# Two-layer graph convolution with source-row gathers, edge weights and node normalisation

A Trainium2 kernel in raw Bass, and a series of changes to it. Each change is traced through the code, then its result is given.

The kernel runs two edge layers over 103125 edges, cut into 116 groups of seven 128-edge tiles, with four groups to an iteration and 29 iterations to a pass. Source rows reach `g` by indirect DMAs from GpSimd, by row DMAs from the SP and ACT queues and, for picked tiles (those in `PICKS` in the second layer), by matching. In the second layer ACT casts node ids into `early_named` (PSUM) and `late_named` (SBUF), DVE compares them with `node_id_sb` into a `match` buffer, PE multiplies that buffer with `split` into a bank of `w_ps`, and DVE's `join` adds the two halves into `g`. PE then aggregates each group into `sums`, and DVE transposes and accumulates the result. Explicit semaphores order the engines: there `match_done`, `found` and `found_copied` rise by `NP` per iteration `f`, while `named_cast`, `late_cast` and `named_read` rise by one.

## The inputs

The reference program's inputs, by name, type and shape:

~~~text
x: float32 [3125, 160]
src: int32 [103125]
dst: int32 [103125]
edge_attr_4: float32 [103125, 4]
edge_attr_64: float32 [103125, 64]
node_vec1: float32 [3125, 1]
L0_gnn_lin1_ws: float32 [64, 64]
L0_gnn_lin1_wv: float32 [32, 32]
L0_gnn_fc_w1: float32 [64, 64]
L0_gnn_fc_w2: float32 [64, 224]
L0_gnn_sc_ws: float32 [64, 96]
L0_gnn_sc_wv: float32 [32, 32]
L0_gnn_lin2_ws: float32 [96, 96]
L0_gnn_lin2_wv: float32 [128, 32]
L1_gnn_W1: float32 [64, 64]
L1_gnn_W2: float32 [32, 64]
L1_gnn_W3: float32 [64, 32]
L1_gnn_W4: float32 [32, 32]
L1_gnn_W5: float32 [32, 32]
L1_gnn_Ws: float32 [64, 64]
L1_gnn_Wv: float32 [32, 32]
~~~

## The kernel

This version passes the check below. Parts that the changes do not touch are left out, as marked.

~~~python
import numpy as np
from contextlib import ExitStack
import concourse.bass as bass
from concourse import mybir
F32 = mybir.dt.float32
I32 = mybir.dt.int32
F32R = mybir.dt.float32r
ALU = mybir.AluOpType
ACT = mybir.ActivationFunctionType
AXX = mybir.AxisListType.X
RMAX = bass.bass_isa.ReduceOp.max
P = 128
N = 3125
E = 103125
NT = -(-N // P)
NPAD = NT * P
S_CH, V_CH = 64, 32
VC = 3 * V_CH
D = S_CH + VC
W_N = 2 * S_CH + 3 * V_CH
S_OUT = 96
PRE = S_OUT + VC
TILES = 7
CHUNKS = ((0, 4), (4, 7))
GROUP = TILES * P
UNROLL = 4
GROUPS = -(-E // GROUP)
ITERS = GROUPS // UNROLL
assert GROUPS == ITERS * UNROLL
E_PAD = GROUPS * GROUP
REAL = -(-E // P) - (GROUPS - 1) * TILES
SHORT = tuple(tuple(u == UNROLL - 1 and REAL <= a for a, b in CHUNKS) for u in range(UNROLL))
TOP, LOW = (0, 1, 4, 5), (2, 3, 6)
HID = len(TOP) * P
HALVES = 2
PAIR = UNROLL // HALVES
WIN = 32
ACC_W = NPAD + WIN
EPS = 1e-5
BLOCKS = 14
MSG = BLOCKS * WIN
AT_W1, AT_W2, AT_W3, AT_W4, AT_W5 = (12, 13), (2, 4), (9, 10, 11), (5, 8, 1), (0, 3, 6)
PLANE_AT = ((9, 1), (2, 1), (0, 2), (0, 1))
SUM_N = (D, D)
PLANES = tuple(n // WIN for n in SUM_N)
S_ALL, V_ALL = S_OUT + S_CH, 2 * VC
assert S_OUT == VC
ROWS = (S_OUT, D // 2)
PLANES_OF = (((1, 3, 4), tuple(range(PLANES[0]))), (tuple(range(PLANES[1])),) * 2)
BATCH = 5
ROOT_AT = (2, 7, 12, 17)
ROOTS = (0, 18, NT)
BY_ACT = 12
PIECES = ((0, 2), (BY_ACT, 15), (2, 5), (15, 18), (5, 8), (18, 22), (8, BY_ACT), (22, NT))
THIRD = 3
PICKED0 = 2
PICKS = ((0, 6), (1, 6), (2, 6), (3, 5))
MATCH_OF = (0, 1, 2, 1)
BANK_OF = (0, 1, 2, 3)
NP = len(PICKS)
EARLY = NP - 1
LAST_OF = [max((k for k in range(i) if MATCH_OF[k] == MATCH_OF[i]), default=max(k for k in range(NP) if MATCH_OF[k] == MATCH_OF[i]) - NP) - i for i in range(NP)]
PICK_ROWS = (1, NP)
PERIOD = 3
LEAD = ITERS % PERIOD
PERIODS = ITERS // PERIOD
assert LEAD == PERIOD - 1
ROW_TILES = (2, 2)
PARTS = (48, 48, 32)
SHARES = ((12,) * 8 + (12, 12, 8, 0),) * 2
AT_ONCE = 12
assert all(sum(n) == P for n in (PARTS, *SHARES))
RAW = TILES + CHUNKS[0][1]
RAW_SLOTS = 4
RAW_SETS = ((0, 4), (4, 8), (8, RAW))
HEAD_PIECES = ((0, 5), (5, 10), (10, 15), (15, 20), (20, 23), (23, NT))
LOAD_CHECK = "a transfer with a computed address is checked against the table's end"
def build(nc, x, node_vec, x_node, src_idx, src_rows0, src_rows1, src_by_row, node_id, dst_idx, edge_sh, edge_feat, ident, iota, lin_sc, lin_sc_scale,
          fc1, fc2, big0, big0_scale, l1_pair, l1_pair_scale, l1_out, l1_out_scale, out):
    table = [nc.dram_tensor(f"node_table_{l}", (NPAD, D), F32, kind="Internal").ap() for l in range(2)]
    first_rows = nc.dram_tensor("first_rows", (P, RAW * D), F32, kind="Internal").ap()
# ... lines 82 to 85 left out
    with ctx:
        def sb(name, shape, dt=F32):
            return ctx.enter_context(nc.sbuf_tensor(name, shape, dt))
        def ps(name, shape):
            return ctx.enter_context(nc.psum_tensor(name, shape, F32))
        def sem(name):
            return ctx.enter_context(nc.semaphore(name))
        arena_at = -(-nc.sbuf_base // 32) * 32
        ARENA = 2 * HID + 2 * TILES * MSG + HALVES * PAIR * HID + 2 * ACC_W
        arena = sb("arena", [P, ARENA])
        def arena_part(a, n):
            assert a + n <= ARENA
            return arena[:, a:a + n]
        AT_FEAT = 2 * HID + 2 * TILES * MSG
        AT_ACC0 = AT_FEAT + HALVES * PAIR * HID
        work = arena_part(0, AT_FEAT)
        feat = arena_part(AT_FEAT, HALVES * PAIR * HID).rearrange("p (h c) -> p h c", h=HALVES)
        acc0_all = arena_part(AT_ACC0, 2 * ACC_W).rearrange("p (r n) -> p r n", r=2)
        acc0 = acc0_all[0:ROWS[0], :, :]
        acc1 = sb("acc1", [P, 2, ACC_W])
        acc = (acc0, acc1[0:ROWS[1], :, :])
        hT = acc1[:, :, 0:NPAD]
        X = sb("X", [P, NT, D])
        H_at = -(-nc.sbuf_base // 32) * 32
        H = sb("H", [P, NT, D])
# ... lines 111 to 154 left out
        lin_sb = sb("lin_sb", [S_OUT, 2, UNROLL * WIN])
        hid = work[:, 0:2 * HID].rearrange("p (b c) -> p b c", b=2)
        prod = work[:, 2 * HID:].rearrange("p (b t c) -> p b t c", b=2, t=TILES)
        by_tile = lambda row: row.rearrange("p (t e) -> p t e", e=P)
        match0 = by_tile(acc1[:, 1, 0:NPAD])
        SPLIT = NT * 2 * D
        assert SPLIT + 2 * NPAD <= ARENA and NPAD <= NT * D
        split = nc.alloc_sbuf_tensor_at("split", [P, NT, 2 * D], F32R, offset=arena_at)
        match = [nc.alloc_sbuf_tensor_at(f"match{b}", [P, NT, P], F32R, offset=at)
                 for b, at in enumerate((arena_at + 4 * SPLIT, arena_at + 4 * (SPLIT + NPAD), H_at))]
        raw = prod[:, 1, :, :].rearrange("p t c -> p (t c)")[:, 0:RAW * (D + 1)].rearrange("p (t c) -> p t c", c=D + 1)
        rawT = work[:, 0:2 * HID].rearrange("p (s c n) -> p s c n", c=2, n=P)
        blank = prod[:, 0, :, :].rearrange("p t c -> p (t c)")[:, 0:HID]
        big0_k = prod[:, 0, :, :].rearrange("p t c -> p (t c)")[:, 0:PLANES[0] * PRE].rearrange("p (m c) -> p m c", c=PRE)
        w_ps = ps("w_ps", [P, 2, 4, 256])
        banks = w_ps[:].rearrange("p h t c -> p (h t c)").rearrange("p (b c) -> p b c", c=512)
        hid_ps = ps("hid_ps", [P, HID])
        sums = ps("sums", [P, 2, 512])
        mixed = ps("mixed", [P, 512])
        hot = mixed[:, 0:TILES * WIN].rearrange("p (t n) -> p t n", n=WIN)
        steps = mixed[:, TILES * WIN:(TILES + 1) * WIN]
        wanted = mixed[:, 512 - P:512]
        early_named = hid_ps[:, 0:EARLY * P].rearrange("p (i e) -> p i e", e=P)
        late_named = arena_part(SPLIT + 2 * NPAD, P)
        wanted_of = [early_named[:, i, :] for i in range(EARLY)] + [late_named]
        assert len(wanted_of) == NP and EARLY * P <= HID
        BANKS = 4
        CHUNK_N = [slice(c, min(c + 512, NPAD)) for c in range(0, NPAD, 512)]
        batches = [range(b, b + BATCH) for b in range(0, NT, BATCH)]
        x_in = [sem(f"x_in{b}") for b in range(len(batches))]
        dst_in = sem("dst_in")
        lin_in = sem("lin_in")
        a_in = sem("a_in")
        src_in = sem("src_in")
        src_seen = sem("src_seen")
        src_first = sem("src_first")
        blank_set = sem("blank_set")
        blank_used = sem("blank_used")
        raw_in = [sem(f"raw_in{h}") for h in range(len(RAW_SETS))]
        raw_step = sem("raw_step")
        raw_root = sem("raw_root")
# ... lines 196 to 266 left out
        def load_feat(sp, chunk, h):
            sp.dma_start(feat[:, h, :], edge_feat[bass.ds(chunk, 1), :, :].rearrange("a p c -> (a p) c")).then_inc(feat_in[h], 16)
        def load_named(sp, layer, it):
            n = PICK_ROWS[layer]
            sp.dma_start(named[:, 0:n, :].rearrange("p u e -> p (u e)"),
                         (src_rows0, src_rows1)[layer][bass.ds(it, 1), :].to_broadcast([P, n * P])).then_inc(named_in[layer], 16)
# ... lines 273 to 280 left out
        def root(act, tiles, n, var_done, root_done):
            at = slice(tiles[0], tiles[-1] + 1)
            act.wait_ge(var_done, n + 1)
            nc.scalar.activation(rstd[:, at], mean_var[:, at, 1], ACT.Sqrt, bias=eps_col[:, 0:1]).then_inc(root_done, 1)
        def invert(dve, tiles, n, root_done, half_done, ready):
            at = slice(tiles[0], tiles[-1] + 1)
            dve.wait_ge(root_done, n + 1)
            nc.vector.reciprocal(rstd[:, at], rstd[:, at]).then_inc(half_done, 1)
            dve.wait_ge(half_done, n + 1)
            nc.vector.scalar_tensor_tensor(out=shift[:, at], in0=mean_var[:, at, 0], scalar=-1.0, in1=rstd[:, at],
                                           op0=ALU.mult, op1=ALU.mult).then_inc(ready, 1)
        def normalise(t, ready):
            nc.scalar.activation(H[:, t, :], X[:, t, :], ACT.Relu, scale=rstd[:, t:t + 1], bias=shift[:, t:t + 1]).then_inc(ready, 1)
        class Steps:
            def __init__(self, dve, done):
                self.dve, self.done, self.n = dve, done, 0
            def __call__(self, ins):
                self.n += 1
                ins.then_inc(self.done, 1)
                self.dve.wait_ge(self.done, self.n)
# ... lines 301 to 327 left out
        def gpsimd_head(pool):
            def raw_rows(h):
                for i in range(*RAW_SETS[h]):
                    nc.gpsimd.indirect_dma_start(
                        out=raw[:, i, :], out_offset=None, in_=x_node,
                        in_offset=bass.IndirectOffsetOnAxis(ap=src[:, i:i + 1], axis=0),
                    ).then_inc(raw_in[h], 16)
            nc.gpsimd.memset(blank, 0.0).then_inc(blank_set, 1)
            nc.gpsimd.memset(acc0[:, :, NPAD:ACC_W], 0.0).then_inc(pad_clear, 1)
            nc.gpsimd.memset(pool_sb[:], 0.0).then_inc(pool_set, 1)
            pool.wait_ge(pool_set, 1)
# ... lines 339 to 367 left out
        def turn_out(act, t):
            act.wait_ge(hT_turned, t + 1)
            nc.scalar.activation(hT[:, :, t * P:(t + 1) * P], sums[:, t % 2, 0:2 * P].rearrange("p (c n) -> p c n", c=2),
                                 ACT.Copy).then_inc(hT_ready, 1)
        def vector_head(dve):
            then = Steps(dve, setup_step)
            by_group = dst[:].rearrange("p (g t) -> p g t", t=TILES)
            def rows(tiles):
                for t in tiles:
                    dve.wait_ge(lin_done, t + 1)
                    nc.vector.tensor_scalar(H[:, t, :], banks[:, t % BANKS, 0:D], a_col[:, t:t + 1], None,
                                            ALU.mult).then_inc(rows_ready, 1)
            def spread_batch(b):
                dve.wait_ge(x_in[b], 16)
                spread(dve, batches[b], b, stats_step, var_step)
            def invert_batch(b):
                invert(dve, batches[b], b, root_done, norm_step, norm_ready)
# ... lines 385 to 434 left out
        def raw_shift(dve, h):
            dve.wait_ge(raw_step, 2 * h + 2)
            for i in range(*RAW_SETS[h]):
                nc.vector.tensor_scalar(raw[:, i, 0:D], raw[:, i, 0:D], raw_var[:, i, 0:1], 0.0,
                                        ALU.subtract, ALU.max).then_inc(raw_ready, 1)
# ... lines 440 to 450 left out
        def windows(then):
            wide = [P, GROUPS, TILES]
            then(nc.vector.tensor_tensor(rel[:].rearrange("p (g t) -> p g t", t=TILES),
                                         dst[:].rearrange("p (g t) -> p g t", t=TILES),
                                         first[:].unsqueeze(2).to_broadcast(wide), ALU.subtract))
            then(nc.vector.tensor_copy(place[:], first[0:1, :]))
            then(nc.vector.tensor_copy(place_i[:], place[:]))
# ... lines 458 to 471 left out
        def vector_self(dve):
# ... lines 473 to 476 left out
            nc.vector.tensor_tensor(big0_sb[:], big0_sb[:], big0_k, ALU.mult).then_inc(big0_ready, 1)
            dve.wait_ge(sc_ready[0], len(CHUNK_N))
            dve.wait_ge(pad_clear, 1)
            dve.wait_ge(edges_in, 48)
            dve.wait_ge(turns_set, 1)
        def scalar_self(act):
            for i in range(RAW):
# ... lines 484 to 490 left out
                nc.scalar.activation(rawT[:, i % RAW_SLOTS, :, :], sums[:, i % 2, 0:2 * P].rearrange("p (c n) -> p c n", c=2),
                                     ACT.Copy).then_inc(rawT_ready, 1)
            for j, at in enumerate(CHUNK_N):
                act.wait_ge(sc_done[0], j + 1)
                nc.scalar.activation(acc0[:, 0, at], sums[0:S_OUT, 0, 0:at.stop - at.start], ACT.Copy).then_inc(sc_ready[0], 1)
            nc.scalar.activation(warm[:], zero[:], ACT.Silu)
            act.wait_ge(turns_set, 1)
        def tensor_self(pe):
# ... lines 499 to 521 left out
            for r in range(2):
                pe.wait_ge(sc_ready[r], len(CHUNK_N))
            pe.wait_ge(turns_set, 1)
            pe.wait_ge(first_ready, RAW)
            pe.wait_ge(edges_in, 48)
        def tensor_head(pe):
            pe.wait_ge(blank_set, 1)
            for i in range(5):
                last = nc.tensor.matmul(hid_ps[:], blank[:, 0:P], blank, start=True, stop=True)
            last.then_inc(blank_used, 1)
            pe.wait_ge(lin_ready, 1)
# ... lines 533 to 552 left out
        def edge_layer(layer):
            L = f"l{layer}_"
# ... lines 555 to 558 left out
            lin_out = lin_sb[0:rows_of, :, :]
            gathered = [[sem(L + f"gathered{u}{h}") for h in range(len(CHUNKS))] for u in range(UNROLL)]
            hid_done = sem(L + "hid_done")
            silu_done = sem(L + "silu_done")
# ... lines 563 to 565 left out
            sel_done = sem(L + "sel_done")
            agg_done = sem(L + "agg_done")
            turn_done = sem(L + "turn_done")
            lin2_done = sem(L + "lin2_done")
            lin2_copied = sem(L + "lin2_copied")
            acc_done = sem(L + "acc_done")
            gather_begun = sem(L + "gather_begun")
            pass_left = sem(L + "pass_left")
            named_read = sem(L + "named_read")
            row_landed = [sem(L + f"row_landed{i}") for i in range(2)]
            named_cast = sem(L + "named_cast")
            late_cast = sem(L + "late_cast")
            match_done = sem(L + "match_done")
            found = sem(L + "found")
            found_copied = sem(L + "found_copied")
            pass_of = {}
            def picks_at(o, s, ahead):
                u, nxt = (o + ahead) % UNROLL, (o + ahead) // UNROLL
                if s is not None and s + ahead >= GROUPS:
                    return []
                return [(i, nxt) for i in range(NP) if PICKS[i][0] == u]
            def exists(i, s):
                return s is None or s < GROUPS and PICKS[i][1] < tiles_of(s)
            def fetched(s):
                return s is None or UNROLL <= s < GROUPS - UNROLL
            found_at = sums[:, 0, 256:256 + D]
            def tiles_of(s):
                return REAL if s == GROUPS - 1 else TILES
            def passes(eng):
                total = eng.value_load(turns_i[0:1, 2:3], min_val=1, max_val=-(-N // WIN))
                return eng.Fori(0, total)
            def pass_over(eng, r):
                end = eng.snap(GROUPS * r + GROUPS)
                eng.wait_ge(acc_done, end)
                eng.sem_inc(pass_left, 1)
# ... lines 601 to 621 left out
            def slot(p, u, j):
                if u == UNROLL - 1 and j >= CHUNKS[1][0] and 0 <= p < ROW_TILES[layer]:
                    n = j - CHUNKS[1][0]
                    return (UNROLL * TILES - 3 + 2 * n) if p == 0 else (UNROLL * TILES - 2 + n)
                return u * TILES + j
            def by_row_at(p, u, j):
                return j == TILES - 1 and u == UNROLL - 1 and 0 <= p < ROW_TILES[layer]
            def load_by_row(eng, i, k):
                eng.dma_start(by_row[i][:], src_by_row[bass.ds((PERIODS + 1) * i + k, 1), :]).then_inc(by_row_in[layer][i], 16)
            def fetch_rows(eng, which, i, a, b):
                to = slot(i, UNROLL - 1, TILES - 1)
                for c in range(a, b, AT_ONCE):
                    d = min(c + AT_ONCE, b)
                    _, nodes = nc.values_load_multi_w_load_instructions(by_row[i][0:1, c:d], engines=(which,), min_val=0, max_val=N - 1,
                                                                        skip_runtime_bounds_check_because=LOAD_CHECK)
                    for k, node in zip(range(c, d), nodes):
                        eng.dma_start(g[k:k + 1, to, :], table[layer][bass.ds(node, 1), :]).then_inc(row_landed[i], 16)
            def begin_rows(eng, i, f, e, again):
                if again:
                    eng.wait_ge(prod_done if own_weights else agg_done, eng.snap((2 if own_weights else 1) * UNROLL * f))
                eng.wait_ge(by_row_in[layer][i], eng.snap(16 * e + 16))
                eng.sem_inc(pass_left, 1)
            def sync(sp):
                if not own_weights:
                    load_named(sp, layer, 0)
                load_by_row(sp, 0, 0)
                with passes(sp) as r:
                    q = sp.snap(ITERS * r)
                    sp.wait_ge((rows_out, rows1_out)[layer], 16 * (len(HEAD_PIECES), len(pieces))[layer])
                    sp.sem_inc(pass_left, 1)
                    e = sp.snap(PERIODS * r)
# ... lines 653 to 659 left out
                    for it in range(PERIOD * PERIODS, ITERS):
                        f = sp.snap(q + it)
                        more_rows(sp, f, it)
                        if it == ITERS - 1:
                            if own_weights:
# ... lines 665 to 671 left out
                    end = sp.snap(16 * f + 32)
                    if own_weights:
                        for h in range(HALVES):
                            sp.wait_ge(feat_in[h], end)
                    sp.wait_ge(named_in[layer], end)
                    rows_end(sp, 0, r)
            def rows_end(eng, i, r):
                eng.wait_ge(by_row_in[layer][i], eng.snap(16 * PERIODS * r + 16 * (PERIODS + 1)))
                eng.sem_inc(pass_left, 1)
            def sync_turn(sp, f, it, part, e, k):
                a, b = sum(PARTS[:part]), sum(PARTS[:part + 1])
                some = a + (b - a) // 4
                if not own_weights:
                    more_rows(sp, f, it)
                if part == 0:
                    begin_rows(sp, 0, f, e, not isinstance(k, int))
                fetch_rows(sp, mybir.EngineType.SP, 0, a, some)
                if own_weights:
                    more_rows(sp, f, it)
                more_feat(sp, f, it, 0)
                fetch_rows(sp, mybir.EngineType.SP, 0, some, b)
                more_feat(sp, f, it, 1)
                if part == PERIOD - 1:
                    load_by_row(sp, 0, k + 1)
            def more_feat(sp, f, it, h):
                if own_weights:
                    used = sp.snap(UNROLL * f + (h + 1) * PAIR)
                    sp.wait_ge(hid_done, used)
                    if isinstance(it, int):
                        load_feat(sp, (HALVES * it + HALVES + h) % (HALVES * ITERS), h)
                    else:
                        load_feat(sp, sp.snap(HALVES * it + (HALVES + h)), h)
            def more_rows(sp, f, it):
                sp.wait_ge(named_read, sp.snap(f + 1))
                load_named(sp, layer, (it + 1) % ITERS if isinstance(it, int) else sp.snap(it + 1))
            def wait_gathered(eng, f, it, u, h):
                ours = 16 * (CHUNKS[h][1] - CHUNKS[h][0])
                brought = own_weights and u * TILES + CHUNKS[h][1] <= RAW
                if brought and isinstance(it, int) and it == 0:
                    eng.wait_ge(first_ready, u * TILES + CHUNKS[h][1])
                    eng.wait_ge(first_back, eng.snap(pass_of[eng] + 1))
                    return
                turns = eng.snap((ITERS - 1) * pass_of[eng] + it) if SHORT[u][h] or brought else f
                eng.wait_ge(gathered[u][h], ours * turns + (0 if brought else ours))
            def gpsimd(pool):
                def gather(f, it, u):
# ... lines 718 to 732 left out
                    else:
                        others |= {j for v, j in PICKS if v == u}
                    for h, (a, b) in enumerate(CHUNKS):
                        own = [j for j in range(max(a, skip), min(b, n)) if j not in others]
                        for j in own:
                            missing = b - max(a, skip) - len(own) if j == own[-1] else 0
                            nc.gpsimd.indirect_dma_start(
                                out=g[:, slot(p, u, j), :], out_offset=None, in_=table[layer],
                                in_offset=bass.IndirectOffsetOnAxis(ap=src[:, TILES * group + j:TILES * group + j + 1], axis=0),
                            ).then_inc(gathered[u][h], 16 + 16 * missing)
                with passes(pool) as r:
                    q = pool.snap(ITERS * r)
                    pool.wait_ge((rows_out, rows1_out)[layer], 16 * (len(HEAD_PIECES), len(pieces))[layer])
                    pool.sem_inc(gather_begun, 1)
                    for it in range(ITERS):
# ... lines 748 to 757 left out
            def scalar(act):
                def silu(f, o, s):
                    act.wait_ge(hid_done, UNROLL * f + (o + 1))
                    if s is None or s >= 2:
                        act.wait_ge(w_done, 2 * UNROLL * f + (2 * o - 2))
                    nc.scalar.activation(hid[:, o % 2, :], hid_ps[:], ACT.Silu,
                                         scale=float(S_CH) ** -0.5).then_inc(silu_done, 1)
                def copy(f, end):
                    act.wait_ge(lin2_done, f + end)
                    nc.scalar.activation(lin_out, lin_ps, ACT.Copy).then_inc(lin2_copied, 1)
                def put(f, first):
                    act.wait_ge(found, f + 1)
                    if not first:
                        act.wait_ge(prod_done, 2 * UNROLL * f + 2 * (PICKED0 + 1 - UNROLL))
                    nc.scalar.activation(g[:, slot(-1, PICKED0, TILES - 1), :], found_at, ACT.Copy).then_inc(found_copied, 1)
                def cast_early(f, nxt):
                    act.wait_ge(named_in[layer], 16 * f + (16 * nxt + 16))
                    if nxt:
                        act.wait_ge(match_done, NP * f + EARLY)
                    nc.scalar.activation(early_named, named[:, 0:EARLY, :], ACT.Copy).then_inc(named_cast, 1)
                def cast_late(f, nxt):
                    if nxt:
                        act.wait_ge(match_done, NP * f + NP)
                    nc.scalar.activation(late_named, named[:, EARLY, :], ACT.Copy).then_inc(late_cast, 1)
                    act.wait_ge(named_cast, f + (nxt + 1))
                    act.wait_ge(late_cast, f + (nxt + 1))
                    act.sem_inc(named_read, 1)
                def row_part(f, it, o, s, p, e, k):
                    if ROW_TILES[layer] < 2 or o >= UNROLL or p < -1 or (p == PERIOD - 1 and s is not None):
                        return
                    part = (p + 1) % PERIOD
                    tile = e if part else e + 1
                    n = part * UNROLL + o
                    shares = SHARES[layer]
                    a, b = sum(shares[:n]), sum(shares[:n + 1])
                    if b > a == 0:
                        begin_rows(act, 1, f, tile, p >= 0)
                    fetch_rows(act, mybir.EngineType.Activation, 1, a, b)
                    if b > a and b == P:
                        load_by_row(act, 1, k + 1)
                def stage(f, it, o, s, p, e, k):
                    if own_weights:
                        if s == GROUPS - 1:
                            nc.scalar.activation(acc[1][:, 1, :], zero[0:ROWS[1], :].to_broadcast([ROWS[1], ACC_W]),
                                                 ACT.Copy).then_inc(acc1_clear, 1)
                        if o == 1:
                            if fetched(s):
                                put(f, s == 1)
                            else:
                                act.sem_inc(found_copied, 1)
                    else:
                        if s == 0:
                            cast_early(f, 0)
                            cast_late(f, 0)
                    if own_weights:
                        if s == 0:
                            silu(f, 0, 0)
                        if s is None or s + 1 < GROUPS:
                            silu(f, o + 1, None if s is None else s + 1)
                    if o % UNROLL == own_weights and (s is None or s >= UNROLL):
                        copy(f, 1 if o >= UNROLL else 0)
                    if not own_weights and (s is None or s < GROUPS - UNROLL):
                        if o == 0:
                            cast_early(f, 1)
                        if o == 2:
                            cast_late(f, 1)
                    row_part(f, it, o, s, p, e, k)
                if ROW_TILES[layer] == 2:
                    load_by_row(act, 1, 0)
                with passes(act) as r:
                    stages(act, r, stage, GROUPS + 2)
                    if ROW_TILES[layer] == 2:
                        rows_end(act, 1, r)
            def vector(dve):
                def select(f, it, o, s):
                    if s is None or s >= 2:
                        dve.wait_ge(agg_done, UNROLL * f + (o - 1))
                    if s != 0:
# ... lines 836 to 846 left out
                def match_rows(f):
                    dve.wait_ge(named_in[layer], 16 * f + 32)
                    dve.wait_ge(match_done, f + 1)
                    nc.vector.tensor_copy(wanted, named[:, 0, :]).then_inc(named_read, 1)
                    dve.wait_ge(named_read, f + 2)
                    dve.wait_ge(found, f + 1)
                    wide = [P, NT, P]
                    nc.vector.tensor_tensor(match0, wanted.unsqueeze(1).to_broadcast(wide),
                                            node_id_sb[:].unsqueeze(2).to_broadcast(wide),
                                            ALU.is_equal).then_inc(match_done, 1)
                def compare(f, i, nxt, s):
                    if not exists(i, s):
                        dve.wait_ge(match_done, NP * f + (NP * nxt + i))
                        dve.sem_inc(match_done, 1)
                        return
                    dve.wait_ge(named_cast if i < EARLY else late_cast, f + (nxt + 1))
                    n = NP * nxt + i + LAST_OF[i] + 1
                    if not (s is not None and s < UNROLL and n <= 0):
                        dve.wait_ge(found, NP * f + n)
                    wide = [P, NT, P]
                    nc.vector.tensor_tensor(match[MATCH_OF[i]][:], wanted_of[i].unsqueeze(1).to_broadcast(wide),
                                            node_id_sb[:].unsqueeze(2).to_broadcast(wide),
                                            ALU.is_equal).then_inc(match_done, 1)
                def join(f, p, i, nxt, s):
                    if not exists(i, s):
                        dve.wait_ge(found_copied, NP * f + (NP * nxt + i))
                        dve.sem_inc(found_copied, 1)
                        return
                    u, j = PICKS[i]
                    dve.wait_ge(found, NP * f + (NP * nxt + i + 1))
                    nc.vector.tensor_reduce(g[:, slot(p, u, j), :], banks[:, BANK_OF[i], 0:2 * D].rearrange("p (h c) -> p c h", h=2),
                                            AXX, ALU.add).then_inc(found_copied, 1)
                def products(f, it, o, h, s, p, e):
                    u = o % UNROLL
                    dve.wait_ge(w_done, 2 * UNROLL * f + (2 * o + h + 1))
                    wait_gathered(dve, f, it, u, h)
                    if h and u == PICKED0 and fetched(s):
                        dve.wait_ge(found_copied, f + 1)
                    elif h and by_row_at(p, u, TILES - 1):
                        dve.wait_ge(row_landed[p], 16 * P * e + 16 * P)
# ... lines 887 to 893 left out
                    def blocks(at):
                        return bass.AP(to.tensor, to.offset + at[0] * WIN,
                                       [*to.ap[0:2], [(at[1] - at[0]) * WIN, len(at)], [1, WIN]])
                    def scalars(at, h):
                        return nc.vector.tensor_tensor(blocks(at), w[:, :, h * S_CH:(h + 1) * S_CH].rearrange("p t (m c) -> p t m c", m=2),
                                                       rows[:, :, 0:S_CH].rearrange("p t (m c) -> p t m c", m=2), ALU.mult)
                    def vectors(at, j, i):
                        m = len(at)
                        nc.vector.tensor_tensor(
                            blocks(at),
# ... lines 904 to 913 left out
                def turn(f, o, s):
                    dve.wait_ge(agg_done, UNROLL * f + (o + 1))
                    if o % UNROLL == 0 and s != 0:
                        dve.wait_ge(lin2_done, f)
                    nc.vector.transpose(turned_all[:, o % UNROLL, 0:planes, :].rearrange("p c n -> p (c n)"),
                                        sums[:, o % 2, 0:width]).then_inc(turn_done, 1)
                def accumulate(f, it, some, end):
                    at = it if end else it - 1
                    bases = [dve.value_load(place_i[0:1, bass.ds(UNROLL * at + o, 1)], min_val=0, max_val=NPAD) for o in some]
                    for o, base in zip(some, bases):
                        if o == 0:
# ... lines 925 to 984 left out
            def tensor(pe):
# ... lines 986 to 993 left out
                def edge_weights(f, o, h, s):
# ... lines 995 to 999 left out
                    for j in range(2):
                        for part, k in ((TOP, 0), (LOW, 1)):
                            if 2 * h + j < len(part) and part[2 * h + j] < tiles_of(s):
                                at = slice(k * S_CH, (k + 1) * S_CH)
                                last = nc.tensor.matmul(w_ps[:, h, part[2 * h + j] - a, 0:W_N],
# ... lines 1005 to 1007 left out
                def aggregate(f, it, o, s, p, e):
                    n = tiles_of(s)
                    pe.wait_ge(sel_done, UNROLL * f + (o + 1))
                    if s is None or s >= 2:
                        pe.wait_ge(turn_done, UNROLL * f + (o - 1))
                    if own_weights and o == 0 and fetched(s):
                        pe.wait_ge(found_copied, f + 1)
                    if o % UNROLL == 1 and (s is None or s >= UNROLL):
                        pe.wait_ge(lin2_copied, f)
                    for j in range(n):
                        if not own_weights and j in (a for a, b in CHUNKS):
                            wait_gathered(pe, f, it, o, 1 if j else 0)
                        if not own_weights and by_row_at(p, o % UNROLL, j):
                            pe.wait_ge(row_landed[p], 16 * P * e + 16 * P)
                        if not own_weights and (o % UNROLL, j) in PICKS:
                            pe.wait_ge(found_copied, NP * f + (PICKS.index((o % UNROLL, j)) + 1))
                        if own_weights and j in (a for a, b in CHUNKS):
                            pe.wait_ge(prod_done, 2 * UNROLL * f + (2 * o + (1 if j else 0) + 1))
# ... lines 1026 to 1036 left out
                            last = nc.tensor.matmul(sums[:, o % 2, 0:D], sel[:, o % 2, j, :],
                                                    g[:, slot(p, o % UNROLL, j), :], **first_last)
                    last.then_inc(agg_done, 1)
                def find0(f, first):
                    if not first:
                        pe.wait_ge(turn_done, UNROLL * f - 1)
                    pe.wait_ge(match_done, f + 1)
                    for t in range(NT):
                        last = nc.tensor.matmul(found_at, match0[:, t, :], H[:, t, :], start=(t == 0), stop=(t == NT - 1))
                    last.then_inc(found, 1)
                def find(f, i, nxt, s):
                    if not exists(i, s):
                        pe.wait_ge(found, NP * f + (NP * nxt + i))
                        pe.sem_inc(found, 1)
                        return
                    pe.wait_ge(match_done, NP * f + (NP * nxt + i + 1))
                    for t in range(NT):
                        last = nc.tensor.matmul(banks[:, BANK_OF[i], 0:2 * D], match[MATCH_OF[i]][:, t, :], split[:, t, :],
                                                start=(t == 0), stop=(t == NT - 1))
                    last.then_inc(found, 1)
                def lin2(f, end):
                    pe.wait_ge(turn_done, UNROLL * f + UNROLL * end)
                    for r in range(2):
                        of = PLANES_OF[layer][r]
                        for m in of:
# ... lines 1062 to 1065 left out
                def stage(f, it, o, s, p, e, k):
                    before = None if s is None else s - 1
                    if not own_weights:
                        if s == 0:
                            pe.wait_ge(split_ready, 1)
                            for i, nxt in picks_at(o, s, 0):
                                find(f, i, nxt, s)
                        for i, nxt in picks_at(o, s, 1) if s is None or s < GROUPS else []:
                            find(f, i, nxt, None if s is None else s + 1)
                    elif o == 1:
                        if fetched(s):
                            find0(f, s == 1)
                        else:
                            pe.sem_inc(found, 1)
                    if own_weights:
                        if s == 0:
                            hidden(f, 0, 0)
                        if s is None or s < GROUPS:
                            edge_weights(f, o, 0, s)
                            if tiles_of(s) == TILES:
                                edge_weights(f, o, 1, s)
                        if s is None or s + 1 < GROUPS:
                            hidden(f, o + 1, None if s is None else s + 1)
                        if s == UNROLL - 1:
                            pe.wait_ge(big0_ready, 1)
                        if s is None or 1 <= s <= GROUPS:
                            aggregate(f, it, o - 1, before, p, e)
                    else:
                        if s is None or s < GROUPS:
                            aggregate(f, it, o, s, p, e)
                    if o % UNROLL == own_weights and (s is None or s >= UNROLL):
                        lin2(f, 1 if o >= UNROLL else 0)
                with passes(pe) as r:
# ... lines 1099 to 1121 left out
        def scalar_mid(act):
            def gate(t):
                act.wait_ge(node0_done, t + 1)
                if t >= BANKS:
                    act.wait_ge(val_ready, t - BANKS + 1)
                nc.scalar.activation(sig[:, t % BANKS, :], banks[:, t % BANKS, 0:S_OUT], ACT.Sigmoid,
                                     scale=a_col[:, t:t + 1]).then_inc(sig_ready, 1)
# ... lines 1129 to 1137 left out
            act.wait_ge(h1_ready, BY_ACT)
            nc.scalar.activation(split[:, 0:BY_ACT, 0:D], H[:, 0:BY_ACT, :], ACT.Copy).then_inc(upper_ready, 1)
            act.wait_ge(h1_by_dve, len(by_dve))
            nc.scalar.activation(split[:, BY_ACT:, 0:D], H[:, BY_ACT:, :], ACT.Copy).then_inc(upper_ready, 1)
            nc.scalar.activation(acc[1][:, 0, :], zero[0:ROWS[1], :].to_broadcast([ROWS[1], ACC_W]), ACT.Copy).then_inc(acc1_clear, 1)
            for m in range(PLANES[1]):
                act.wait_ge(comp_done, m + 1)
                nc.scalar.activation(big1_sb[:, m, :], banks[:, m % BANKS, 0:D], ACT.Copy).then_inc(comp_copied, 1)
        def vector_mid(dve):
            n = 0
# ... lines 1148 to 1185 left out
            assert n == len(parts)
            dve.wait_ge(h1_by_dve, len(by_dve))
            nc.vector.tensor_tensor(X[:, BY_ACT:, :], X[:, BY_ACT:, :], H[:, BY_ACT:, :], ALU.add).then_inc(added, 1)
            dve.wait_ge(h1_ready, BY_ACT)
# ... lines 1190 to 1200 left out
            dve.wait_ge(split_ready, 1)
            dve.wait_ge(rows1_out, 16 * len(pieces))
        def gpsimd_mid(pool):
            for t in range(NT):
                pool.wait_ge(val_ready, t + 1)
                nc.gpsimd.tensor_tensor(X[:, t, :], X[:, t, :], val[:, t % BANKS, :], ALU.add).then_inc(x_ready, 1)
# ... lines 1207 to 1233 left out
        def store(eng, half):
            for b, tiles in enumerate(thirds):
                if b % 2 == half:
                    at = slice(tiles[0], tiles[-1] + 1)
                    eng.wait_ge(y_ready, b + 1)
                    eng.dma_start(out_v[:, at, :], X[:, at, :]).then_inc(y_out, 16)
        first_layer, second_layer = edge_layer(0), edge_layer(1)
        with nc.Block() as block:
            @block.sync
            def _(sp):
                sync_head(sp)
                first_layer.sync(sp)
                sync_mid(sp)
                second_layer.sync(sp)
                store(sp, 0)
                sp.wait_ge(y_out, 16 * len(thirds))
            @block.gpsimd
            def _(pool):
                gpsimd_head(pool)
                pool.wait_ge(src_in, 16)
                pool.sem_inc(src_seen, 1)
                first_layer.gpsimd(pool)
                gpsimd_mid(pool)
                second_layer.gpsimd(pool)
            @block.scalar
            def _(act):
                scalar_head(act)
                scalar_self(act)
                first_layer.scalar(act)
                scalar_mid(act)
                second_layer.scalar(act)
                store(act, 1)
# ... lines 1266 to 1275 left out
            def _(pe):
                tensor_head(pe)
                tensor_self(pe)
                first_layer.tensor(pe)
                tensor_mid(pe)
                second_layer.tensor(pe)
                tensor_tail(pe)
def _layer0_planes(ws, wv, sign):
    full = np.zeros((4, BLOCKS, WIN, PRE), np.float32)
    def put(k, at, half, to, weights):
        full[k, at[half], :, to] = weights
# ... lines 1287 to 1324 left out
def _node_weights(lin_s, lin_v, sc_s, sc_v):
    to = np.zeros((P, S_ALL + V_ALL), np.float32)
    to[0:S_CH, 0:S_ALL] = np.concatenate([sc_s, lin_s], 1)
    for i in range(3):
        to[P - VC + i:P:3, S_ALL + i * V_CH:S_ALL + (i + 1) * V_CH] = lin_v
        to[P - VC + i:P:3, S_ALL + VC + i:S_ALL + V_ALL:3] = sc_v
    return to
def _block_rows(full):
    c = np.zeros((P, 2, full.shape[1]), np.float32)
    c[:, 0] = full[0:P]
    c[0:D - P, 1] = full[P:D]
    return c
def _square(s, v):
    full = np.zeros((D, s.shape[1] + 3 * v.shape[1]), np.float32)
    full[0:S_CH, 0:s.shape[1]] = s
    for i in range(3):
        full[S_CH + i:D:3, s.shape[1] + i::3] = v
    return full
def _ones(value, *shape):
    return np.full(shape, value, np.float32)
def kernel(x, src, dst, edge_attr_4, edge_attr_64, node_vec1, L0_gnn_lin1_ws, L0_gnn_lin1_wv, L0_gnn_fc_w1,
# ... lines 1346 to 1349 left out
    A = lambda v: np.asarray(v)
    def pad(v, n, mode="constant"):
        v = A(v)
        return np.pad(v, [(0, n - v.shape[0])] + [(0, 0)] * (v.ndim - 1), mode=mode)
# ... lines 1354 to 1379 left out
    arrays = {
# ... lines 1381 to 1392 left out
        "iota": np.tile(np.arange(WIN, dtype=np.float32), (P, 1)),
# ... lines 1394 to 1406 left out
    args = [nc.dram_tensor(n + "_dram", v.shape, mybir.dt.from_np(v.dtype), kind="ExternalInput").ap()
            for n, v in arrays.items()]
    out = nc.dram_tensor("out_dram", (NPAD, D), F32, kind="ExternalOutput").ap()
# ... lines 1410 to 1413 left out
~~~

## The check

Each version is built for the chip and then run in the instruction-level simulator with its race detector on. The run must end, and the outputs must be finite and agree with the reference within bounds. A version can fail by a data race (a PSUM bank conflict among them), a semaphore race, a deadlock, NaN or inf, wrong values, a read of memory that it has not written, or a refusal by the build. The simulator fills memory that was never written with NaN and refuses most reads of bytes that still belong to an earlier tile.

## Change 1, to the kernel above

This one passes the check and is taken as given; some later changes start from it.

~~~diff
--- before.py
+++ after.py
@@ -54,11 +54,11 @@
 PIECES = ((0, 2), (BY_ACT, 15), (2, 5), (15, 18), (5, 8), (18, 22), (8, BY_ACT), (22, NT))
 THIRD = 3
 PICKED0 = 2
-PICKS = ((0, 6), (1, 6), (2, 6), (3, 5))
-MATCH_OF = (0, 1, 2, 1)
-BANK_OF = (0, 1, 2, 3)
+PICKS = ((0, 6), (1, 5), (1, 6), (2, 6), (3, 5))
+MATCH_OF = (0, 1, 2, 0, 1)
+BANK_OF = (0, 1, 2, 3, 1)
 NP = len(PICKS)
-EARLY = NP - 1
+EARLY = 4
 LAST_OF = [max((k for k in range(i) if MATCH_OF[k] == MATCH_OF[i]), default=max(k for k in range(NP) if MATCH_OF[k] == MATCH_OF[i]) - NP) - i for i in range(NP)]
 PICK_ROWS = (1, NP)
 PERIOD = 3
@@ -856,7 +856,6 @@
                                             ALU.is_equal).then_inc(match_done, 1)
                 def compare(f, i, nxt, s):
                     if not exists(i, s):
-                        dve.wait_ge(match_done, NP * f + (NP * nxt + i))
                         dve.sem_inc(match_done, 1)
                         return
                     dve.wait_ge(named_cast if i < EARLY else late_cast, f + (nxt + 1))
@@ -869,7 +868,6 @@
                                             ALU.is_equal).then_inc(match_done, 1)
                 def join(f, p, i, nxt, s):
                     if not exists(i, s):
-                        dve.wait_ge(found_copied, NP * f + (NP * nxt + i))
                         dve.sem_inc(found_copied, 1)
                         return
                     u, j = PICKS[i]
~~~

## Change 2, on top of change 1

~~~diff
--- before.py
+++ after.py
@@ -809,6 +809,11 @@
                         if s == 0:
                             cast_early(f, 0)
                             cast_late(f, 0)
+                        if s is None or s < GROUPS - UNROLL:
+                            if o == 1:
+                                cast_early(f, 1)
+                            if o == 3:
+                                cast_late(f, 1)
                     if own_weights:
                         if s == 0:
                             silu(f, 0, 0)
@@ -856,6 +861,7 @@
                                             ALU.is_equal).then_inc(match_done, 1)
                 def compare(f, i, nxt, s):
                     if not exists(i, s):
+                        dve.wait_ge(match_done, NP * f + (NP * nxt + i))
                         dve.sem_inc(match_done, 1)
                         return
                     dve.wait_ge(named_cast if i < EARLY else late_cast, f + (nxt + 1))
@@ -868,6 +874,7 @@
                                             ALU.is_equal).then_inc(match_done, 1)
                 def join(f, p, i, nxt, s):
                     if not exists(i, s):
+                        dve.wait_ge(found_copied, NP * f + (NP * nxt + i))
                         dve.sem_inc(found_copied, 1)
                         return
                     u, j = PICKS[i]
~~~

The change adds cast_early at o == 1 and cast_late at o == 3 beside the existing calls, and restores the waits before sem_inc in compare and join. Two things are to be checked: whether named_cast and late_cast rise by exactly the one step per iteration that compare counts on, and whether named_read lets load_named refill named only after its last reader.

In the first iteration of a pass ACT runs `cast_early(f, 0)` and `cast_late(f, 0)` at `s == 0`, which brings `named_cast` to f + 1. The call kept at `o == 0` runs `cast_early(f, 1)` and makes it f + 2. The added call at `o == 1` runs `cast_early(f, 1)` once more and makes it f + 3, where `compare` counts on f + 2.

The repeated call writes the same 512 columns of `hid_ps`. It waits for `named_in` at 16f + 32 and `match_done` at 5f + 4, the values that the first call already waited for, and neither is raised by the first call's write. ACT's own wait on `named_cast` at f + 2 stands in `cast_late(f, 1)`, which comes later. The Trainium skill's page on ScalarE activation LUTs says that back-to-back ACTIVATEs overlap, so queue order does not finish one write of `hid_ps` before the next: the two race.

`named_read` is a second fault. `cast_late` now raises it twice per iteration, so `more_rows` at f = 2 finds 3 before row 2 is cast. The write pair comes earlier, in the first two stages.

Verdict: it fails with a data race.

Result: the version failed with a data race.

~~~text
RaceCondition: Single-core race (core 0)
WRITE(hid_ps) without proper synchronization with prior op WRITE(hid_ps) which is Activation instruction #1471, but this WRITE is only synchronized with Activation instructions through #1470.
Prior Instruction I-12202 : ACT Activation wait:S[l1_match_done]>=R[Activation_tmp_12199] out=[dt.float32@hid_ps_set:[[512, 128], [1, 512]]] in=[dt.int32@named_set:[[640, 128], [1, 512]], 0, 1, 0] func=ActivationFunctionType.Copy  update:S[l1_named_cast]++1
Current Instruction I-12205 : ACT Activation wait:S[l1_match_done]>=R[Activation_tmp_12199] out=[dt.float32@hid_ps_set:[[512, 128], [1, 512]]] in=[dt.int32@named_set:[[640, 128], [1, 512]], 0, 1, 0] func=ActivationFunctionType.Copy  update:S[l1_named_cast]++1
~~~

## Change 3, on top of change 1

~~~diff
--- before.py
+++ after.py
@@ -809,6 +809,11 @@
                         if s == 0:
                             cast_early(f, 0)
                             cast_late(f, 0)
+                        if s is None or s < GROUPS - UNROLL:
+                            if o == 1:
+                                cast_early(f, 1)
+                            if o == 3:
+                                cast_late(f, 1)
                     if own_weights:
                         if s == 0:
                             silu(f, 0, 0)
@@ -816,11 +821,6 @@
                             silu(f, o + 1, None if s is None else s + 1)
                     if o % UNROLL == own_weights and (s is None or s >= UNROLL):
                         copy(f, 1 if o >= UNROLL else 0)
-                    if not own_weights and (s is None or s < GROUPS - UNROLL):
-                        if o == 0:
-                            cast_early(f, 1)
-                        if o == 2:
-                            cast_late(f, 1)
                     row_part(f, it, o, s, p, e, k)
                 if ROW_TILES[layer] == 2:
                     load_by_row(act, 1, 0)
@@ -856,6 +856,7 @@
                                             ALU.is_equal).then_inc(match_done, 1)
                 def compare(f, i, nxt, s):
                     if not exists(i, s):
+                        dve.wait_ge(match_done, NP * f + (NP * nxt + i))
                         dve.sem_inc(match_done, 1)
                         return
                     dve.wait_ge(named_cast if i < EARLY else late_cast, f + (nxt + 1))
@@ -868,6 +869,7 @@
                                             ALU.is_equal).then_inc(match_done, 1)
                 def join(f, p, i, nxt, s):
                     if not exists(i, s):
+                        dve.wait_ge(found_copied, NP * f + (NP * nxt + i))
                         dve.sem_inc(found_copied, 1)
                         return
                     u, j = PICKS[i]
~~~

The change moves the next iteration's cast_early and cast_late from o == 0 and 2 to o == 1 and 3, ahead of copy, and restores the waits in compare and join. Two things are to be checked: whether the casts' waits on match_done can be met without stalling an engine they depend on, and whether find refills bank 1 only after join has read it.

In the second layer `copy` runs at `o % UNROLL == 0`, so ACT issues `copy(f, 0)` at o 0, `cast_early(f, 1)` at 1 and `cast_late(f, 1)` at 3. PE's wait for `lin2_copied` at f is served by that copy, ahead of both casts. `cast_early` needs `match_done` at 5f + 4; the compares of picks 0 to 3 need `named_cast` at f + 1, an earlier cast. `cast_late` needs 5f + 5, and pick 4's compare needs `late_cast` at f + 1, also earlier. Neither cast holds back what it waits for, and each count still rises once per iteration.

Bank 1 serves picks 1 and 4. PE issues pick 4's `find` in stage 2, behind stage 1's `aggregate`, whose tile 5 waits for `found_copied` at 5f + 2, so pick 1's `join` has read. The next pick 1 is found in stage 0, behind the `aggregate` of o 3, whose tile 5 waits for 5f + 5. Matmuls start in program order. In group 115 `REAL` is 1, pick 4 is absent, and bank 1 is not rewritten there.

Verdict: it passes the check.

Result: the version passed the check.

## Change 4, on top of change 3

~~~diff
--- before.py
+++ after.py
@@ -58,7 +58,7 @@
 MATCH_OF = (0, 1, 2, 0, 1)
 BANK_OF = (0, 1, 2, 3, 1)
 NP = len(PICKS)
-EARLY = 4
+EARLY = 3
 LAST_OF = [max((k for k in range(i) if MATCH_OF[k] == MATCH_OF[i]), default=max(k for k in range(NP) if MATCH_OF[k] == MATCH_OF[i]) - NP) - i for i in range(NP)]
 PICK_ROWS = (1, NP)
 PERIOD = 3
@@ -175,9 +175,9 @@
         steps = mixed[:, TILES * WIN:(TILES + 1) * WIN]
         wanted = mixed[:, 512 - P:512]
         early_named = hid_ps[:, 0:EARLY * P].rearrange("p (i e) -> p i e", e=P)
-        late_named = arena_part(SPLIT + 2 * NPAD, P)
-        wanted_of = [early_named[:, i, :] for i in range(EARLY)] + [late_named]
-        assert len(wanted_of) == NP and EARLY * P <= HID
+        late_named = (hid_ps[:, EARLY * P:HID], wanted)
+        wanted_of = [early_named[:, i, :] for i in range(EARLY)] + list(late_named)
+        assert len(wanted_of) == NP and (EARLY + 1) * P == HID
         BANKS = 4
         CHUNK_N = [slice(c, min(c + 512, NPAD)) for c in range(0, NPAD, 512)]
         batches = [range(b, b + BATCH) for b in range(0, NT, BATCH)]
@@ -681,13 +681,10 @@
             def sync_turn(sp, f, it, part, e, k):
                 a, b = sum(PARTS[:part]), sum(PARTS[:part + 1])
                 some = a + (b - a) // 4
-                if not own_weights:
-                    more_rows(sp, f, it)
                 if part == 0:
                     begin_rows(sp, 0, f, e, not isinstance(k, int))
                 fetch_rows(sp, mybir.EngineType.SP, 0, a, some)
-                if own_weights:
-                    more_rows(sp, f, it)
+                more_rows(sp, f, it)
                 more_feat(sp, f, it, 0)
                 fetch_rows(sp, mybir.EngineType.SP, 0, some, b)
                 more_feat(sp, f, it, 1)
@@ -778,7 +775,8 @@
                 def cast_late(f, nxt):
                     if nxt:
                         act.wait_ge(match_done, NP * f + NP)
-                    nc.scalar.activation(late_named, named[:, EARLY, :], ACT.Copy).then_inc(late_cast, 1)
+                    nc.scalar.activation(late_named[0], named[:, EARLY, :], ACT.Copy)
+                    nc.scalar.activation(late_named[1], named[:, EARLY + 1, :], ACT.Copy).then_inc(late_cast, 1)
                     act.wait_ge(named_cast, f + (nxt + 1))
                     act.wait_ge(late_cast, f + (nxt + 1))
                     act.sem_inc(named_read, 1)
@@ -856,7 +854,6 @@
                                             ALU.is_equal).then_inc(match_done, 1)
                 def compare(f, i, nxt, s):
                     if not exists(i, s):
-                        dve.wait_ge(match_done, NP * f + (NP * nxt + i))
                         dve.sem_inc(match_done, 1)
                         return
                     dve.wait_ge(named_cast if i < EARLY else late_cast, f + (nxt + 1))
@@ -869,7 +866,6 @@
                                             ALU.is_equal).then_inc(match_done, 1)
                 def join(f, p, i, nxt, s):
                     if not exists(i, s):
-                        dve.wait_ge(found_copied, NP * f + (NP * nxt + i))
                         dve.sem_inc(found_copied, 1)
                         return
                     u, j = PICKS[i]
@@ -1046,7 +1042,6 @@
                     last.then_inc(found, 1)
                 def find(f, i, nxt, s):
                     if not exists(i, s):
-                        pe.wait_ge(found, NP * f + (NP * nxt + i))
                         pe.sem_inc(found, 1)
                         return
                     pe.wait_ge(match_done, NP * f + (NP * nxt + i + 1))
~~~

The change splits late_named between hid_ps and wanted with EARLY at 3, moves more_rows in sync_turn, and drops the waits before sem_inc in compare, join and find. Two things are to be checked: whether found, match_done and found_copied count only finished picks, and whether cast_late's writes to hid_ps and mixed stay apart from other engines' accesses to those banks.

`REAL` is 1, so the absent pick is index 4 in group 115. There `pe.sem_inc(found, 1)` now stands without its wait. The Trainium skill's page on PSUM says that a sequencer instruction waits for earlier ones to be dispatched, not completed, so `found` no longer certifies pick 3's 25 matmuls. This fault belongs to iteration 28 of a pass; the other place is met first.

`hid_ps` holds 512 fp32 columns, 2048 bytes, one bank. At `s == 0` ACT issues `cast_early(f, 0)`, which writes columns 0 to 383 and raises `named_cast`. `cast_late(f, 0)` follows at once, and its first activation writes `late_named[0]`, columns 384 to 511 of the same bank, with no `then_inc`.

Pick 0's `compare` has i below `EARLY`, so it waits for `named_cast` at f + 1. Its `found` wait is skipped, because n is 0 - 2 + 1 = -1. DVE then reads `early_named[:, 0, :]` on all 128 partitions while ACT's write to the bank is unordered. `late_cast` guards picks 3 and 4 alone. By that same page, disjoint columns of one bank and quadrant still collide.

Verdict: it fails with a data race.

Result: the version failed with a data race.

~~~text
PsumBankConflict: PSUM bank conflict (core 0): DVE READ(hid_ps) and the earlier Activation WRITE(hid_ps) both use PSUM bank 4, partitions 0-31, and nothing orders them: the earlier instruction is Activation instruction #1470 and engine DVE is only synchronized with Activation instructions through #1469. Two engines may not access one 2048-byte PSUM bank within the same 32-partition quadrant at the same time, reads included and whether or not their bytes overlap (here partitions 0-127 on Activation and 0-127 on DVE): the bank is one single-ported RAM per partition and the hardware does not arbitrate. On trn2 the NEFF runs to completion and NRT reports TRAINIUM_NC_ERROR_TYPE_PSUM_COLLISION (NRT_EXEC_COMPLETED_WITH_ERR, code 1004), a colliding read can return corrupted data and a colliding Activation or DVE write is mostly dropped; measured for every pairing of a PE write, an Activation read or write and a DVE read or write in one block, clean across quadrants and across banks. Order the two with a semaphore wait, or put them on different banks. (neuron-cc's scheduler fences such pairs, in a pass concourse does not run; Tile serializes the accesses to each PSUM bank.)
[cut]
~~~
